# A change to a kernel

A Trainium2 kernel in raw Bass. Each change is traced through the code before it is run; then its result is given, and at the end why.

## The inputs

The reference program's inputs, by name, type and shape:

~~~text
x: float32 [16, 256, 320]
ctx_2048: float32 [16, 256, 512]
fside_S_0: float32 [256]
L0_xattn_Wq: float32 [320, 320]
L0_xattn_Wk: float32 [512, 320]
L0_xattn_Wv: float32 [512, 320]
L0_xattn_Wk_ip: float32 [512, 320]
L0_xattn_Wv_ip: float32 [512, 320]
L0_xattn_Wout: float32 [320, 320]
L0_xattn_bout: float32 [320]
L1_xattn_W_q: float32 [320, 320]
L1_xattn_W_k: float32 [512, 320]
L1_xattn_W_v: float32 [512, 320]
L1_xattn_W_k_ip: float32 [512, 320]
L1_xattn_W_v_ip: float32 [512, 320]
L1_xattn_W_out: float32 [320, 320]
L1_xattn_b_out: float32 [320]
~~~

## The kernel

This version passes the check below. Parts that the changes do not touch are left out, as marked.

~~~python
from contextlib import ExitStack
import concourse.bass as bass
from concourse import mybir
F32 = mybir.dt.float32
F32R = mybir.dt.float32r
I32 = mybir.dt.int32
ALU = mybir.AluOpType
ACT = mybir.ActivationFunctionType
AX = mybir.AxisListType
B, S, C, CD, H, D = 16, 256, 320, 512, 20, 16
T = 256
HG = 4
NGRP = H // HG
SLOT = 32
CK, CC = 112, (0, 112, 208)
TWICE = 3 * CK - C
CO, TWICE_O = (0, 112, 209), 3 * CK - C - 1
MT = [(0, 112), (112, 112), (224, 96)]
OF_GROUP = ((0,), (0, 1), (1,), (1, 2), (2,))
KC = CD // 128
Q_PARTS = (0, 1, 0)
K_PARTS = (0, 0, 1)
KQ, KM = 65, 65
STACKS = 2 * len(Q_PARTS)
LEAD, ROWS = 11, 2
SCALE = float(D) ** -0.5
EPS = 1e-12
ROOT_STEPS, ROOT_SEED = 12, float(0x5f3759df)
NP = 8
S1, G1 = B * H, B * NGRP
T0, T1 = -2 * H, 2 * S1 + 4 * H
NT0, NI0, NV0, TRK0 = 77, T - 77, D + 1, KM + 4
NT, NI, NV, TRK1 = T - 4, 4, D + 6, KM + 2
N2 = NT - 128
NIP = B * NI
NS, NZ = 4, 6
AT0 = dict(q=(-9, -5, -1), k=(-8, -4, 0), spill=(-7, -3, 1), x_in=-22, xts=-14, c_in=-15, cts=-1, tl=2, norm=3, g0=3, tpt=4,
           sem=6, v=(10, 14, 18), xb_in=53, num=44, hst=49, htl=50, om=(64, 67), y=(65, 68), yt=(72, 73), out=69, out_t=74)
AT1 = dict(q=(0, 4, 9), k=(1, 5, 10), spill=(2, 6, 11), x_in=-22, xts=-9, c_in=-15, ctn=-4, cts=-2, v=(6, 8), gr=(12, 13), gl=(13, 14),
           kbd=9, scm=17, vip_in=38, vip=46, cmb=48, rs=((48, 49, 50, 51, 52, 53), (48, 49, 50, 51, 52, 53)), inv=56, f0=60, f2=61, sub=64, tx=65, sum=68, f1=71,
           ptt=72, hst=(74, 76), htl=(75, 77), om=(78, 82), y=(79, 83), out=84, xb_in=66)
NORM, ONCE = -9, -6
ROOTS = tuple(range(2 * H, 2 * H + 32, 4))
FILL0, WV0, WO0 = 4 - H, (-7 - H, -3 - H), -8
WQ_IN, WQ_HI, WQ_LO = S1 - 39, S1 - 35, S1 - 34
WK_IN, WK_HI, WK_LO = S1 - 38, S1 - 33, S1 - 32
WV_IN, WV_HI, WV_LO = S1 - 28, S1 - 24, S1 - 23
WO_IN, WO_HI, WO_LO = S1 + 28, S1 + 32, S1 + 33
MASKS_IN, SMALL, PADS, SEL_IN = S1 - 21, S1 - 19, S1 - 30, S1 - 16
ONES_OF = (S1 - 18, S1 + 2)
def of0(t, off):
    b, r = divmod(t - off, H)
    return b + 1 if r == 0 and 0 <= b + 1 < B else None
def of1(t, off):
    return of0(t - S1, off)
def both(t, off0, off1):
    return [b for b in (of0(t, off0), None if of1(t, off1) is None else B + of1(t, off1)) if b is not None]
def due_group(t, off, lo=0, hi=2 * G1):
    g, r = divmod(t - off, HG)
    return g if r == 0 and lo <= g < hi else None
def stacked(b):
    return 16 * STACKS * b + (16 if b > B else 0)
def mrows(g):
    return 16 * (g // 2 + 1)
class Ring:
    def __init__(self, banks):
        self.banks, self.freed, self.until, self.bank = banks, [None] * len(banks), [T0] * len(banks), {}
    def take(self, key, freed, until, among):
        n = min(range(among), key=lambda i: self.until[i])
        free, self.freed[n], self.until[n] = self.freed[n], freed, until
        self.bank[key] = self.banks[n]
        return self.bank[key], free
def product(e, out, pairs):
    for n, (lhs, rhs) in enumerate(pairs):
        ins = e.matmul(out, lhs, rhs, start=(n == 0), stop=(n == len(pairs) - 1))
    return ins
def product3(e, out, lhs, rhs, cut_l, cut_r, chunks):
    return product(e, out, [(cut_l(lhs[i], c), cut_r(rhs[j], c)) for c in range(chunks) for i, j in ((0, 0), (1, 0), (0, 1))])
def semaphores(nc, ctx, names):
    return {n: ctx.enter_context(nc.semaphore("s_" + n)) for n in names.split()}
def whole(w_dr):
    return w_dr.rearrange("(k p) n -> p k n", p=128)
def build(nc, ctx, a, parts_h, sel_h, rows_h, vall, x1, x1_t, out):
    def tiles(stack):
        def sb(name, shape, dt=F32):
            return stack.enter_context(nc.sbuf_tensor(name, shape, dt))
        def pair(name, shape):
            return sb(name + "H", shape, F32R), sb(name + "L", shape, F32R)
        return sb, pair
    with ExitStack() as raw:
        sb, _ = tiles(raw)
        WQR, WKR, WVR, WOR = ([sb(f"{n}R{i}", [128, k, C]) for i in range(2)] for n, k in (("WQ", 3), ("WK", KC), ("WV", KC), ("WO", 3)))
    sb, pair = tiles(ctx)
    WQ, WK, WV, WO = pair("WQ", [128, 3, C]), pair("WK", [128, KC, C]), pair("WV", [128, KC, C]), pair("WO", [128, 3, C])
    IDENT, MASK, HALF = sb("IDENT", [128, 128]), sb("MASK", [128, 2]), sb("HALF", [128, NIP])
    XT, XTS = sb("XT", [128, 3, S]), pair("XTS", [128, 3, S])
    CT, CTS = sb("CT", [128, KC, T]), pair("CTS", [128, KC, T])
    QKF, PARTS = sb("QKF", [128, 3, 2 * S]), sb("PARTS", [128, 3, 2, 2 * S], F32R)
    QS, KS = sb("QS", [TRK0, H, S], F32R), sb("KS", [TRK0, H, T], F32R)
    MX, MN, NH = sb("MX", [128, 2, 2, 2 * HG]), sb("MN", [128, 2, 2, 4 * HG], F32R), sb("NH", [128, 2, 8 * HG])
    P, PVS = sb("P", [128, NP, 2 * S]), sb("PVS", [128, 2 * S])
    HS, HT, XB = sb("HS", [128, 2, C + 1]), pair("HT", [128, 3, S]), sb("XB", [128, 2, C])
    VB = sb("VB", [128, 2, 2, H, SLOT])
    KIP, RN = sb("KIP", [128, 3, NIP]), sb("RN", [128, 2, NIP])
    ZS = [sb(f"ZS{k}", [128, S]) for k in range(3)]
    with ExitStack() as first:
        sb, pair = tiles(first)
        with ExitStack() as raw:
            WVIR = [raw.enter_context(nc.sbuf_tensor(f"WVIR{i}", [128, KC, C], F32)) for i in range(2)]
        WVI = pair("WVI", [128, KC, C])
        VA, TA, ST = sb("VA", [NT0, 2, H, SLOT]), sb("TA", [128, 2, 2 * S]), sb("ST", [128, 2, 2 * S])
        SN, TMP = sb("SN", [128, 2, 2, NI0]), sb("TMP", [128, 2, 2, NI0])
        G0, TP, TPT, TPM = sb("G0", [NT0, T]), sb("TP", [128, 2, NT0]), sb("TPT", [NT0, S]), sb("TPM", [128, 4, 2])
        ON0 = sb("ON0", [128, 2, 2, 2, H * NV0])
        YT = sb("YT", [128, 3, S])
        R1, IPONE = sb("R1", [128, 2, 2, H]), sb("IPONE", [128, H])
    with ExitStack() as second:
        sb, pair = tiles(second)
        PH, KMASK, KBD = sb("PH", [128, NS, 2 * S], F32R), sb("KMASK", [128, 8, 4]), sb("KBD", [128, 3, 8, 4])
        VMASK, E21 = sb("VMASK", [80, C]), sb("E21", [128, SLOT])
        sb("in_wvi", [128, 32])
        SC, RZ = sb("SC", [128, 3, 2, 80]), sb("RZ", [128, 2, H])
        sb("in_va", [128, 118])
        VIP = sb("VIP", [80, 2, C + 1])
        PM, ZP = sb("PM", [128, 2, 2 * S]), sb("ZP", [128, 2, 2 * S])
        GH, GL = sb("GH", [128, 2, 3, 128], F32R), sb("GL", [128, 2, 3, 128], F32R)
        ZS += [sb(f"ZS{k}", [128, S]) for k in range(3, 5)]
        sb("in_tp", [128, 58])
        ON1, FU, NRM = sb("ON1", [128, 2, 2, H * NV]), sb("FU", [128, 5, 2, 80]), sb("NRM", [128, 4, 2, H])
        PT, FM = sb("PT", [80, S]), sb("FM", [128, 3, 2, H])
    ZS += [PVS[:, S:2 * S]]
    def bank(name):
        return ctx.enter_context(nc.psum_tensor(name, [128, 512], F32))
    NAT = [bank(f"NAT{k}") for k in range(2)]
    TR = [bank(f"TR{k}") for k in range(2)]
    PV = bank("PV")
    ring = Ring([bank(f"MISC{k}") for k in range(2)] + [bank("GP")])
    GP = ring.banks[2]
    def take(key, freed, t, slots=None):
        return ring.take(key, freed, t + (slots or (1.3 if t < S1 else 0.8)), 3 if t < S1 - 2 else 2)
    flat = P[:, :, :].rearrange("p r n -> p (r n)")
    ki_raw, vi_raw = (flat[:, n:n + KC * C].rearrange("p (k n) -> p k n", n=C) for n in (0, KC * C))
    CIP, SQ = (flat[:, n:n + KC * NIP].rearrange("p (k n) -> p k n", n=NIP) for n in (2 * KC * C, 2 * KC * C + KC * NIP))
    ONES, VALL = flat[:, 3072:3200], flat[0:NIP, 3200:3200 + C]
    q = semaphores(nc, ctx, "w_q w_k w_v w_o w_rest sel x_in c_in xn_in spilled0 spilled1 spilled2 stack0 stack1 stack2 stack3 stack4 "
                   "mrow0 mrow1 mxw0 mxw1 store store_t fill clear clear_q w_hi w_lo xt_hi xt_lo ct_hi ct_lo qk qk_f qk_hi qk_lo "
                   "tl tpm texp tp tpt tpts g0 g0s snm sn stm st vm v nat mx nh nm tr sum exp pv pvs ont on "
                   "rec num hs hst ht_hi ht_lo om y yt yts w_cip w_ip once once_s once_q norm rn vall_out "
                   "sel_h clear1 w1_q w1_k w1_v w1_o w1_m w1_hi w1_lo ready pads vfix gr vc gh gl ctn vip_in vip kbd scm sc ph pm gp zp zs "
                   "cmb g0z fill0 nrm fu fexp tx ptt pt")
    FILLS = 6
    block = ctx.enter_context(nc.Block())
    def of_v(b):
        return 3 * min(b, B) + 2 * max(b - B, 0)
    def heads_of(b):
        return ON1[:, b % 2, :, :].rearrange("p a (h s) -> p a h s", s=NV)
    def tr_free(e, s):
        if s >= 2:
            e.wait_ge(q["sum"] if s - 2 < S1 else q["exp"], s - 1)
    def root_step(e, b, n):
        z, y, w = NRM[:, 0, :, :], NRM[:, 1, :, :], NRM[:, 2, :, :]
        if n == 0:
            if b == 0:
                e.wait_ge(q["hs"], B)
                e.wait_ge(q["pv"], G1)
            e.wait_ge(q["on"], G1 + NGRP * (b + 1))
            e.tensor_scalar(z, heads_of(b)[:, :, :, D + 5], 1e-30, None, ALU.max).then_inc(q["nrm"], 1)
# ... lines 168 to 179 left out
    def parts_low(e, b, m):
        mn, w = MT[m][1], S + T if b < B else S + NT
        e.tensor_tensor(PARTS[0:mn, m, 1, 0:w], QKF[0:mn, m, 0:w], PARTS[0:mn, m, 0, 0:w].bitcast(F32), ALU.subtract).then_inc(q["qk_lo"], 1)
    @block.tensor
    def _(e):
        for t in range(T0, T1):
            for off, lo, hi, width in ((HG + 4, 0, G1, 4), (HG + 5, G1, 2 * G1, 2)):
                g = due_group(t, off, lo, hi)
                if g is not None:
                    k, free = take(("on", g), (q["on"], g + 1), t, 0.5)
                    e.wait_ge(*free)
                    e.wait_ge(q["pvs"], g + 1)
                    for i in range(width):
                        ins = e.transpose(k[:, i * 128:(i + 1) * 128], PVS[:, i * 128:(i + 1) * 128], IDENT[:, :])
                    ins.then_inc(q["ont"], 1)
            b = of0(t, AT0["hst"])
            if b is not None:
                for i in range(2):
                    k, free = take(("hst", b, i), (q["ht_lo"], 2 * b + i + 1), t, 1.5 + 0.2 * i)
                    e.wait_ge(*free)
                    if i == 0:
                        e.wait_ge(q["hs"], b + 1)
                    for c, c0 in enumerate(CO):
                        ins = e.transpose(k[0:CK, c * 128:(c + 1) * 128], HS[:, i, c0:c0 + CK], IDENT[:, :])
                    ins.then_inc(q["hst"], 1)
            b = of0(t, AT0["sem"])
# ... lines 206 to 219 left out
            if 0 <= s < 2 * S1:
                b, h = divmod(s, H)
                if s == 0:
                    e.wait_ge(q["w_rest"], 3 * 16)
# ... lines 224 to 322 left out
            for i, off in enumerate(AT1["hst"]):
                b = of1(t, off)
                if b is not None:
                    k, free = take(("hst", B + b, i), (q["ht_lo"], 2 * (B + b) + i + 1), t, 1.4)
# ... lines 327 to 335 left out
            for i in range(2):
                for b in both(t, AT0["om"][i], AT1["om"][i]):
# ... lines 338 to 343 left out
                    e.wait_ge(q["ht_lo"], 2 * b + i + 1)
# ... lines 345 to 384 left out
            if b is not None:
                k, free = take(("tpt", b), (q["tpts"], b + 1), t)
                e.wait_ge(*free)
                if b == 0:
                    e.wait_ge(q["w_rest"], 3 * 16)
# ... lines 390 to 451 left out
    def _(e):
# ... lines 453 to 458 left out
        for t in range(T0, T1):
            g = due_group(t, HG + 4, 0, G1)
            if g is not None:
                b, hg = divmod(g, NGRP)
                if b >= 2 and hg == 0:
                    e.wait_ge(q["hs"], b - 1)
                e.wait_ge(q["ont"], g + 1)
                e.copy(ON0[:, b % 2, :, :, :].rearrange("p v a (h s) -> p (v a) h s", s=NV0)[:, :, HG * hg:HG * hg + HG, :],
                       ring.bank["on", g][:, :].rearrange("p (v h s) -> p v h s", v=4, s=SLOT)[:, :, :, 0:NV0]).then_inc(q["on"], 1)
            g = due_group(t, HG + 5, G1)
            if g is not None:
                b, hg = divmod(g - G1, NGRP)
                if g == G1:
                    e.wait_ge(q["hs"], B)
                if b >= 2 and hg == 0:
                    e.wait_ge(q["tx"], b - 1)
                e.wait_ge(q["ont"], g + 1)
                e.copy(heads_of(b)[:, :, HG * hg:HG * hg + HG, :],
                       ring.bank["on", g][:, 0:256].rearrange("p (v h s) -> p v h s", v=2, s=SLOT)[:, :, :, 0:NV]).then_inc(q["on"], 1)
            b = of0(t, AT0["hst"])
            if b is not None:
                for i in range(2):
                    if b:
                        e.wait_ge(q["om"], 2 * (b - 1) + i + 1)
                    e.wait_ge(q["hst"], 2 * b + i + 1)
                    e.copy(HT[0][0:CK, :, i * 128:(i + 1) * 128],
                           ring.bank["hst", b, i][0:CK, 0:384].rearrange("p (c q) -> p c q", c=3)).then_inc(q["ht_hi"], 1)
            b = of0(t, AT0["sem"])
# ... lines 487 to 512 left out
            for off, lo, hi, width in ((HG + 1, 0, G1, 2 * S), (HG + 3, G1, 2 * G1, S)):
                g = due_group(t, off, lo, hi)
                if g is not None:
                    if g:
                        e.wait_ge(q["ont"], g)
                    e.wait_ge(q["pv"], g + 1)
                    e.copy(PVS[:, 0:width], PV[:, 0:width]).then_inc(q["pvs"], 1)
            for m in range(3):
# ... lines 521 to 540 left out
            if b is not None:
                if b == 0:
                    e.wait_ge(q["store_t"], 48 * B)
                else:
                    e.wait_ge(q["hst"], 2 * (B + b))
                e.wait_ge(q["ptt"], b + 1)
                e.copy(PT[:, :], ring.bank["ptt", b][0:80, 0:S]).then_inc(q["pt"], 1)
            for i in range(2):
                b = of1(t, AT1["hst"][i])
                if b is not None:
                    b += B
                    if b:
                        e.wait_ge(q["om"], 2 * (b - 1) + i + 1)
                    e.wait_ge(q["hst"], 2 * b + i + 1)
                    e.copy(HT[0][0:CK, :, i * 128:(i + 1) * 128],
                           ring.bank["hst", b, i][0:CK, 0:384].rearrange("p (c q) -> p c q", c=3)).then_inc(q["ht_hi"], 1)
# ... lines 557 to 685 left out
    def _(e):
# ... lines 687 to 695 left out
        for t in range(T0, T1):
# ... lines 697 to 700 left out
            for n, off in enumerate(AT1["gl"]):
                b = of1(t, off)
                if b is not None:
# ... lines 704 to 711 left out
                    else:
                        e.tensor_tensor(GL[0:N2, p, 2, 0:N2], k[0:N2, 0:N2], GH[0:N2, p, 2, 0:N2].bitcast(F32), ALU.subtract).then_inc(q["gl"], 1)
            for i in range(2):
                for b in both(t, AT0["htl"], AT1["htl"][i]):
                    if b:
                        e.wait_ge(q["om"], 2 * (b - 1) + i + 1)
                    e.wait_ge(q["ht_hi"], 2 * b + i + 1)
# ... lines 719 to 726 left out
                    e.tensor_tensor(XB[:, i, :], ring.bank["om", b, i][:, 0:C], XB[:, i, :], ALU.add).then_inc(q["y"], 1)
# ... lines 728 to 773 left out
            if b is not None:
                if b == 0:
                    e.wait_ge(q["hs"], B)
                    e.wait_ge(q["pv"], G1)
                else:
                    e.wait_ge(q["tx"], b)
                e.wait_ge(q["on"], G1 + NGRP * (b + 1))
                e.reciprocal(RZ[:, :, :], heads_of(b)[:, :, :, D]).then_inc(q["cmb"], 1)
            F = [FU[:, k, :, :].rearrange("p a (h n) -> p a h n", n=4) for k in range(5)]
            b = of1(t, AT1["inv"])
# ... lines 784 to 788 left out
            if b is not None:
# ... lines 790 to 792 left out
                e.tensor_tensor(F[0], heads_of(b)[:, :, :, D + 1:D + 5], NRM[:, 3, :, :].unsqueeze(3).broadcast_to([128, 2, H, 4]),
                                ALU.mult).then_inc(q["fu"], 1)
            b = of1(t, AT1["f2"])
            if b is not None:
                if b == 0:
                    e.wait_ge(q["store_t"], 48 * B)
# ... lines 799 to 822 left out
            if b is not None:
                e.wait_ge(q["hst"], 2 * (B + b))
# ... lines 825 to 867 left out
            if 0 <= s < S1:
# ... lines 869 to 871 left out
                e.scalar_tensor_tensor(PM[:, s % 2, :], P[:, (S1 + s) % NP, :], 2.0, PH[:, s % NS, :].bitcast(F32), ALU.mult,
                                       ALU.subtract).then_inc(q["pm"], 1)
            b = of0(t, AT0["num"])
            if b is not None:
                if b:
                    e.wait_ge(q["hs"], b)
                e.wait_ge(q["on"], NGRP * (b + 1))
                for v in range(2):
                    e.reciprocal(R1[:, v, :, :], ON0[:, b % 2, v, :, :].rearrange("p a (h s) -> p a h s", s=NV0)[:, :, :, D]).then_inc(q["rec"], 1)
                e.wait_ge(q["rec"], 4 * b + 2)
                for i in range(2):
                    e.tensor_scalar(R1[:, 1, i, :], R1[:, 1, i, :], MASK[:, i:i + 1], None, ALU.mult).then_inc(q["rec"], 1)
# ... lines 884 to 899 left out
            if t == FILL0:
                e.wait_ge(q["fill0"], 2)
                e.memset(VA[:, :, :, D:D + 1], 1.0).then_inc(q["fill"], 1)
                e.wait_ge(q["w_rest"], 3 * 16)
                e.tensor_copy(VB[:, :, 0, :, D], IPONE[:, :].unsqueeze(1).broadcast_to([128, 2, H])).then_inc(q["fill"], 1)
                e.memset(VB[:, :, 1, :, D:D + 1], 1.0).then_inc(q["fill"], 1)
                e.memset(HS[:, :, C:C + 1], 1.0).then_inc(q["fill"], 1)
                e.memset(ONES, 1.0).then_inc(q["fill"], 1)
                e.memset(HALF[:, :], 0.5).then_inc(q["fill"], 1)
            if t == WV0[0]:
                e.wait_ge(q["w_hi"], 2)
# ... lines 911 to 922 left out
                e.tensor_scalar(RN[:, 0, :], RN[:, 1, :], EPS, 2.0, ALU.max, ALU.mult).then_inc(q["rn"], 1)
# ... lines 924 to 939 left out
    def _(e):
# ... lines 941 to 943 left out
        for t in range(T0, T1):
            s = t - 2 - S1
            if 0 <= s < S1:
                if s == 0:
                    e.wait_ge(q["stm"], B)
                if s == NZ - 1:
                    e.wait_ge(q["ont"], G1)
# ... lines 951 to 960 left out
            b = of0(t, AT0["num"])
            if b is not None:
                e.wait_ge(q["rec"], 4 * b + 4)
                for v in range(2):
                    x = ON0[:, b % 2, v, :, :].rearrange("p a (h s) -> p a h s", s=NV0)[:, :, :, 0:D]
                    e.tensor_tensor(x, x, R1[:, v, :, :].unsqueeze(3).broadcast_to([128, 2, H, D]), ALU.mult).then_inc(q["num"], 1)
                o = ON0[:, b % 2, :, :, :].rearrange("p v a (h s) -> p v a h s", s=NV0)
                if b:
                    e.wait_ge(q["hst"], 2 * b)
                e.wait_ge(q["num"], 2 * b + 2)
                e.tensor_tensor(HS[:, :, 0:C].rearrange("p a (h d) -> p a h d", d=D), o[:, 0, :, :, 0:D], o[:, 1, :, :, 0:D],
                                ALU.add).then_inc(q["hs"], 1)
# ... lines 973 to 993 left out
                e.tensor_tensor(SQ, CIP, CIP, ALU.mult).then_inc(q["once_q"], 1)
# ... lines 995 to 998 left out
                    e.tensor_tensor(RN[:, 1, own], RN[:, 0, own], HALF[:, 0:8], ALU.pow).then_inc(q["once_q"], 1)
# ... lines 1000 to 1031 left out
    def _(e):
        def load_x(b):
            for c, c0 in enumerate(CC):
                src = a["x_t"][b, c0:c0 + CK, :] if b < B else x1_t[b - B, c0:c0 + CK, :]
                e.dma_start(XT[0:CK, c, :], src).then_inc(q["x_in"], 16)
        def load_ctx(b):
            e.dma_start(CT[:, :, :], a["ctx_t"][b % B].rearrange("(k q) t -> q k t", q=128)).then_inc(q["c_in"], 16)
        def load_rows(dst, w, sem):
            for c, c0 in enumerate(CC):
                e.dma_start(dst[TWICE * (c // 2):CK, c, :], w[c0 + TWICE * (c // 2):c0 + CK, :]).then_inc(sem, 16)
        def load_out(dst, w, bias, sem):
            for c, c0 in enumerate(CC):
                e.dma_start(dst[TWICE_O * (c // 2):CK - c // 2, c, :], w[c0 + TWICE * (c // 2):c0 + CK, :]).then_inc(sem, 16)
            e.dma_start(dst[CK - 1:CK, 2, :], bias).then_inc(sem, 16)
        def spill(b, m):
            m0, mn = MT[m]
            e.wait_ge(q["qk_lo"], 3 * b + m + 1)
            for i in range(2):
                e.dma_start(parts_h[b % 2, i, :, m0:m0 + mn, :].rearrange("j r t -> r j t"),
                            PARTS[0:mn, m, :, i * S:(i + 1) * S].bitcast(F32)).then_inc(q[f"spilled{m}"], 16)
        def stack(b, hg):
            h0, h1 = HG * hg, HG * hg + HG
            for r in range(len(Q_PARTS)):
                for i, dst, parts in ((0, QS, Q_PARTS), (1, KS, K_PARTS)):
                    e.dma_start(dst[16 * r:16 * r + 16, h0:h1, :].bitcast(F32),
                                parts_h[b % 2, i, parts[r], D * h0:D * h1, :].rearrange("(h d) t -> d h t", d=D)).then_inc(q[f"stack{hg}"], 16)
# ... lines 1058 to 1063 left out
        e.dma_start(MASK[:, :], a["mask"]).then_inc(q["w_rest"], 16)
        e.dma_start(IPONE[:, :], a["ip_rows"]).then_inc(q["w_rest"], 16)
        e.dma_start(sel_h[0:4, :], a["sel0"]).then_inc(q["sel_h"], 16)
        e.dma_start(sel_h[4:6, :], a["sel1"]).then_inc(q["sel_h"], 16)
        e.dma_start(WVR[1][:, :, :], whole(a["L0_xattn_Wv"])).then_inc(q["w_v"], 16)
        e.dma_start(WVIR[1][:, :, :], whole(a["L0_xattn_Wv_ip"])).then_inc(q["w_v"], 16)
# ... lines 1070 to 1079 left out
        for t in range(T0, T1):
# ... lines 1081 to 1095 left out
            if g is not None:
# ... lines 1097 to 1102 left out
                if b == B:
                    e.dma_start(KS[KM:TRK1, HG * hg:HG * hg + HG, :].bitcast(F32),
                                sel_h[4:6, :].unsqueeze(1).broadcast_to([2, HG, T])).then_inc(q[f"stack{hg}"], 16)
            for m in range(3):
                for b in both(t, AT0["spill"][m], AT1["spill"][m]):
# ... lines 1108 to 1115 left out
            if b is not None:
                if b < 2:
                    e.wait_ge(q["ready"], 4)
                if b:
                    e.wait_ge(q["vip"], b)
                if b >= 2:
                    e.wait_ge(q["hst"], 2 * (B + b - 1))
# ... lines 1123 to 1185 left out
        for hg in range(NGRP):
            e.wait_ge(q[f"stack{hg}"], stacked(2 * B))
def program(nc, a, out):
    x1 = nc.dram_tensor("x1", (B, S, C), F32, kind="Internal").ap()
    x1_t = nc.dram_tensor("x1_t", (B, C, S), F32, kind="Internal").ap()
    parts = nc.dram_tensor("qk_parts", (2, 2, 2, C, S), F32, kind="Internal").ap()
    sel = nc.dram_tensor("row_sel", (6, T), F32, kind="Internal").ap()
    rows = nc.dram_tensor("max_rows", (2, 32, 128), F32, kind="Internal").ap()
    vall = nc.dram_tensor("v_ip", (B * 4, C), F32, kind="Internal").ap()
    with ExitStack() as ctx:
        build(nc, ctx, a, parts, sel, rows, vall, x1, x1_t, out)
def kernel(**inputs):
    import numpy as np
    import concourse.bacc as _bacc
    from concourse.bass_utils import run_bass_kernel_spmd as _run
    arr = {k: np.ascontiguousarray(v) for k, v in inputs.items()}
    ctx2048 = arr.pop("ctx_2048")
    arr["x_t"] = np.ascontiguousarray(arr["x"].transpose(0, 2, 1))
    arr["ctx_t"] = np.ascontiguousarray(ctx2048.transpose(0, 2, 1))
    arr["ctx_ip_t"] = np.ascontiguousarray(ctx2048[:, -4:, :].transpose(2, 0, 1).reshape(CD, B * 4))
    arr["bias0"] = np.ascontiguousarray(arr.pop("L0_xattn_bout").reshape(1, C))
    arr["bias1"] = np.ascontiguousarray(arr.pop("L1_xattn_b_out").reshape(1, C))
    arr["ident"] = np.eye(128, dtype=np.float32)
    for n, nt in ((0, 77), (1, T - 4)):
        s = np.zeros((2, 2 - n, T), np.float32)
        s[:, 0, :nt] = 1
        if n == 0:
            s[:, 1, nt:] = 1
        arr[f"sel{n}"] = s.reshape(-1, T)
    arr["ip_rows"] = np.repeat((np.arange(128) >= 77).astype(np.float32)[:, None], H, axis=1)
    arr["mask"] = np.ascontiguousarray(arr.pop("fside_S_0").reshape(2, 128).T)
    arr["kmask"] = np.ascontiguousarray(np.repeat((np.arange(128)[:, None] // D == np.arange(8)[None, :])
                                                  .astype(np.float32)[:, :, None], 4, axis=2))
    arr["vmask"] = (np.arange(80)[:, None] // 4 == np.arange(C)[None, :] // D).astype(np.float32)
    nc = _bacc.Bacc("TRN2", target_bir_lowering=False, num_devices=1)
    arrays, args = {}, {}
    for name, v in arr.items():
        arrays[f"in_{name}"] = v
        args[name] = nc.dram_tensor(f"in_{name}", v.shape, mybir.dt.from_np(v.dtype), kind="ExternalInput").ap()
    out = nc.dram_tensor("out_0", (B, S, C), F32, kind="ExternalOutput").ap()
    program(nc, args, out)
    r = _run(nc, [arrays], core_ids=[0])
    return r.results[0]["out_0"]
~~~

## The check

Each version is built for the chip and then run in the instruction-level simulator with its race detector on. The run must end, and the outputs must be finite and agree with the reference within bounds. A version can fail by a data race, a semaphore race, a deadlock, NaN or inf, wrong values, a read of memory that it has not written, or a refusal by the build. The simulator fills memory that was never written with NaN and refuses most reads of bytes that still belong to an earlier tile. The race detector takes semaphore waits and drains, with what follows from them, as order. Queue order serves between TensorE's matmuls and transposes, except in the row-tile case below; on another engine it does not order a compute instruction's write after an earlier compute instruction's read, whatever the distance. It also counts as data races, when nothing orders them, two engines on one PSUM bank and 32-partition quadrant, reads included; two matmuls from different row tiles of one tiling mode into one bank and quadrant; and two Pool instructions in which different Q7 cores both read or both write the same 16 partitions, the cores being counted from each operand's start partition. A wait on an engine's compute instruction covers its earlier compute instructions. Most reads of SBUF or PSUM bytes last written under another tensor's name are refused, padding included.

## Change 1, to the kernel above

~~~diff
--- before.py
+++ after.py
@@ -35,7 +35,7 @@
 NIP = B * NI
 NS, NZ = 4, 6
 AT0 = dict(q=(-9, -5, -1), k=(-8, -4, 0), spill=(-7, -3, 1), x_in=-22, xts=-14, c_in=-15, cts=-1, tl=2, norm=3, g0=3, tpt=4,
-           sem=6, v=(10, 14, 18), xb_in=53, num=44, hst=49, htl=50, om=(64, 67), y=(65, 68), yt=(72, 73), out=69, out_t=74)
+           sem=6, v=(10, 14, 18), xb_in=53, pv_out=HG + 2, sum_in=46, rec=48, rs_out=50, rows_in=(52, 54, 56), mul=(54, 56, 58), hi=(55, 57, 59), lo=(56, 58, 60), om=(64, 67), y=(65, 68), yt=(72, 73), out=69, out_t=74)
 AT1 = dict(q=(0, 4, 9), k=(1, 5, 10), spill=(2, 6, 11), x_in=-22, xts=-9, c_in=-15, ctn=-4, cts=-2, v=(6, 8), gr=(12, 13), gl=(13, 14),
            kbd=9, scm=17, vip_in=38, vip=46, cmb=48, rs=((48, 49, 50, 51, 52, 53), (48, 49, 50, 51, 52, 53)), inv=56, f0=60, f2=61, sub=64, tx=65, sum=68, f1=71,
            ptt=72, hst=(74, 76), htl=(75, 77), om=(78, 82), y=(79, 83), out=84, xb_in=66)
@@ -80,7 +80,7 @@
     return {n: ctx.enter_context(nc.semaphore("s_" + n)) for n in names.split()}
 def whole(w_dr):
     return w_dr.rearrange("(k p) n -> p k n", p=128)
-def build(nc, ctx, a, parts_h, sel_h, rows_h, vall, x1, x1_t, out):
+def build(nc, ctx, a, parts_h, sel_h, rows_h, vall, pv_h, sums_h, x1, x1_t, out):
     def tiles(stack):
         def sb(name, shape, dt=F32):
             return stack.enter_context(nc.sbuf_tensor(name, shape, dt))
@@ -92,7 +92,7 @@
         WQR, WKR, WVR, WOR = ([sb(f"{n}R{i}", [128, k, C]) for i in range(2)] for n, k in (("WQ", 3), ("WK", KC), ("WV", KC), ("WO", 3)))
     sb, pair = tiles(ctx)
     WQ, WK, WV, WO = pair("WQ", [128, 3, C]), pair("WK", [128, KC, C]), pair("WV", [128, KC, C]), pair("WO", [128, 3, C])
-    IDENT, MASK, HALF = sb("IDENT", [128, 128]), sb("MASK", [128, 2]), sb("HALF", [128, NIP])
+    IDENT, MASK, HALF = sb("IDENT", [128, 128]), sb("MASK", [128, 2]), sb("HALF", [128, 8])
     XT, XTS = sb("XT", [128, 3, S]), pair("XTS", [128, 3, S])
     CT, CTS = sb("CT", [128, KC, T]), pair("CTS", [128, KC, T])
     QKF, PARTS = sb("QKF", [128, 3, 2 * S]), sb("PARTS", [128, 3, 2, 2 * S], F32R)
@@ -111,9 +111,10 @@
         VA, TA, ST = sb("VA", [NT0, 2, H, SLOT]), sb("TA", [128, 2, 2 * S]), sb("ST", [128, 2, 2 * S])
         SN, TMP = sb("SN", [128, 2, 2, NI0]), sb("TMP", [128, 2, 2, NI0])
         G0, TP, TPT, TPM = sb("G0", [NT0, T]), sb("TP", [128, 2, NT0]), sb("TPT", [NT0, S]), sb("TPM", [128, 4, 2])
-        ON0 = sb("ON0", [128, 2, 2, 2, H * NV0])
-        YT = sb("YT", [128, 3, S])
-        R1, IPONE = sb("R1", [128, 2, 2, H]), sb("IPONE", [128, H])
+        sb("in_on1", [128, 1392])
+        SUMS, MASKR = sb("SUMS", [80, 2, 128]), sb("MASKR", [80, 128])
+        OT, RB = sb("OT", [CK, 2, 2 * S]), sb("RB", [CK, 2, 2 * S])
+        YT, IPONE = sb("YT", [128, 3, S]), sb("IPONE", [128, H])
     with ExitStack() as second:
         sb, pair = tiles(second)
         PH, KMASK, KBD = sb("PH", [128, NS, 2 * S], F32R), sb("KMASK", [128, 8, 4]), sb("KBD", [128, 3, 8, 4])
@@ -126,7 +127,7 @@
         GH, GL = sb("GH", [128, 2, 3, 128], F32R), sb("GL", [128, 2, 3, 128], F32R)
         ZS += [sb(f"ZS{k}", [128, S]) for k in range(3, 5)]
         sb("in_tp", [128, 58])
-        ON1, FU, NRM = sb("ON1", [128, 2, 2, H * NV]), sb("FU", [128, 5, 2, 80]), sb("NRM", [128, 4, 2, H])
+        ON1, NRM, FU = sb("ON1", [128, 2, 2, H * NV]), sb("NRM", [128, 4, 2, H]), sb("FU", [128, 5, 2, 80])
         PT, FM = sb("PT", [80, S]), sb("FM", [128, 3, 2, H])
     ZS += [PVS[:, S:2 * S]]
     def bank(name):
@@ -145,13 +146,15 @@
     q = semaphores(nc, ctx, "w_q w_k w_v w_o w_rest sel x_in c_in xn_in spilled0 spilled1 spilled2 stack0 stack1 stack2 stack3 stack4 "
                    "mrow0 mrow1 mxw0 mxw1 store store_t fill clear clear_q w_hi w_lo xt_hi xt_lo ct_hi ct_lo qk qk_f qk_hi qk_lo "
                    "tl tpm texp tp tpt tpts g0 g0s snm sn stm st vm v nat mx nh nm tr sum exp pv pvs ont on "
-                   "rec num hs hst ht_hi ht_lo om y yt yts w_cip w_ip once once_s once_q norm rn vall_out "
+                   "rec pv_out sum_in rs_out rows_in0 rows_in1 num hst ht_hi ht_lo om y yt yts w_cip w_ip once once_s once_q norm rn vall_out "
                    "sel_h clear1 w1_q w1_k w1_v w1_o w1_m w1_hi w1_lo ready pads vfix gr vc gh gl ctn vip_in vip kbd scm sc ph pm gp zp zs "
                    "cmb g0z fill0 nrm fu fexp tx ptt pt")
-    FILLS = 6
+    FILLS, PV_OUTS = 8, HG * 16
     block = ctx.enter_context(nc.Block())
     def of_v(b):
         return 3 * min(b, B) + 2 * max(b - B, 0)
+    def of_ht(b, i):
+        return 3 * b + 3 if b < B else 3 * B + 2 * (b - B) + i + 1
     def heads_of(b):
         return ON1[:, b % 2, :, :].rearrange("p a (h s) -> p a h s", s=NV)
     def tr_free(e, s):
@@ -161,9 +164,9 @@
         z, y, w = NRM[:, 0, :, :], NRM[:, 1, :, :], NRM[:, 2, :, :]
         if n == 0:
             if b == 0:
-                e.wait_ge(q["hs"], B)
+                e.wait_ge(q["ht_lo"], 3 * B)
                 e.wait_ge(q["pv"], G1)
-            e.wait_ge(q["on"], G1 + NGRP * (b + 1))
+            e.wait_ge(q["on"], NGRP * (b + 1))
             e.tensor_scalar(z, heads_of(b)[:, :, :, D + 5], 1e-30, None, ALU.max).then_inc(q["nrm"], 1)
             return
         e.wait_ge(q["nrm"], ROOT_STEPS * b + n)
@@ -183,25 +186,14 @@
     @block.tensor
     def _(e):
         for t in range(T0, T1):
-            for off, lo, hi, width in ((HG + 4, 0, G1, 4), (HG + 5, G1, 2 * G1, 2)):
-                g = due_group(t, off, lo, hi)
-                if g is not None:
-                    k, free = take(("on", g), (q["on"], g + 1), t, 0.5)
-                    e.wait_ge(*free)
-                    e.wait_ge(q["pvs"], g + 1)
-                    for i in range(width):
-                        ins = e.transpose(k[:, i * 128:(i + 1) * 128], PVS[:, i * 128:(i + 1) * 128], IDENT[:, :])
-                    ins.then_inc(q["ont"], 1)
-            b = of0(t, AT0["hst"])
-            if b is not None:
+            g = due_group(t, HG + 5, G1)
+            if g is not None:
+                k, free = take(("on", g), (q["on"], g - G1 + 1), t, 0.5)
+                e.wait_ge(*free)
+                e.wait_ge(q["pvs"], g + 1)
                 for i in range(2):
-                    k, free = take(("hst", b, i), (q["ht_lo"], 2 * b + i + 1), t, 1.5 + 0.2 * i)
-                    e.wait_ge(*free)
-                    if i == 0:
-                        e.wait_ge(q["hs"], b + 1)
-                    for c, c0 in enumerate(CO):
-                        ins = e.transpose(k[0:CK, c * 128:(c + 1) * 128], HS[:, i, c0:c0 + CK], IDENT[:, :])
-                    ins.then_inc(q["hst"], 1)
+                    ins = e.transpose(k[:, i * 128:(i + 1) * 128], PVS[:, i * 128:(i + 1) * 128], IDENT[:, :])
+                ins.then_inc(q["ont"], 1)
             b = of0(t, AT0["sem"])
             if b is not None:
                 k, free = take(("sn", b), (q["sn"], b + 1), t, 0.6)
@@ -220,7 +212,7 @@
             if 0 <= s < 2 * S1:
                 b, h = divmod(s, H)
                 if s == 0:
-                    e.wait_ge(q["w_rest"], 3 * 16)
+                    e.wait_ge(q["w_rest"], 4 * 16)
                     e.wait_ge(q["clear"], 3)
                     e.wait_ge(q["clear_q"], 1)
                 if h % HG == 0:
@@ -323,7 +315,7 @@
             for i, off in enumerate(AT1["hst"]):
                 b = of1(t, off)
                 if b is not None:
-                    k, free = take(("hst", B + b, i), (q["ht_lo"], 2 * (B + b) + i + 1), t, 1.4)
+                    k, free = take(("hst", B + b, i), (q["ht_lo"], of_ht(B + b, i)), t, 1.4)
                     e.wait_ge(*free)
                     if i == 0:
                         e.wait_ge(q["tx"], b + 1)
@@ -341,7 +333,7 @@
                         e.wait_ge(q["w_lo"], 4)
                     if i == 0 and b == B:
                         e.wait_ge(q["w1_lo"], 4)
-                    e.wait_ge(q["ht_lo"], 2 * b + i + 1)
+                    e.wait_ge(q["ht_lo"], of_ht(b, i))
                     product3(e, k[:, 0:C], HT, WO, lambda x, c: x[0:CK, c, i * 128:(i + 1) * 128],
                              lambda w, c: w[0:CK, c, :], 3).then_inc(q["om"], 1)
             for i, off in enumerate(AT0["yt"]):
@@ -386,7 +378,7 @@
                 k, free = take(("tpt", b), (q["tpts"], b + 1), t)
                 e.wait_ge(*free)
                 if b == 0:
-                    e.wait_ge(q["w_rest"], 3 * 16)
+                    e.wait_ge(q["w_rest"], 4 * 16)
                 e.wait_ge(q["tp"], b + 1)
                 for i in range(2):
                     ins = e.transpose(k[0:NT0, i * 128:(i + 1) * 128], TP[:, i, :], IDENT[:, :])
@@ -457,32 +449,28 @@
         for c in range(3):
             e.copy(XTS[0][0:CK, c, :], XT[0:CK, c, :]).then_inc(q["xt_hi"], 1)
         for t in range(T0, T1):
-            g = due_group(t, HG + 4, 0, G1)
-            if g is not None:
-                b, hg = divmod(g, NGRP)
-                if b >= 2 and hg == 0:
-                    e.wait_ge(q["hs"], b - 1)
-                e.wait_ge(q["ont"], g + 1)
-                e.copy(ON0[:, b % 2, :, :, :].rearrange("p v a (h s) -> p (v a) h s", s=NV0)[:, :, HG * hg:HG * hg + HG, :],
-                       ring.bank["on", g][:, :].rearrange("p (v h s) -> p v h s", v=4, s=SLOT)[:, :, :, 0:NV0]).then_inc(q["on"], 1)
             g = due_group(t, HG + 5, G1)
             if g is not None:
                 b, hg = divmod(g - G1, NGRP)
-                if g == G1:
-                    e.wait_ge(q["hs"], B)
+                if b == 1 and hg == 0:
+                    e.wait_ge(q["ht_lo"], 3 * B)
+                    e.wait_ge(q["rs_out"], 16 * B)
                 if b >= 2 and hg == 0:
                     e.wait_ge(q["tx"], b - 1)
-                e.wait_ge(q["ont"], g + 1)
+                e.wait_ge(q["ont"], g - G1 + 1)
                 e.copy(heads_of(b)[:, :, HG * hg:HG * hg + HG, :],
                        ring.bank["on", g][:, 0:256].rearrange("p (v h s) -> p v h s", v=2, s=SLOT)[:, :, :, 0:NV]).then_inc(q["on"], 1)
-            b = of0(t, AT0["hst"])
-            if b is not None:
-                for i in range(2):
-                    if b:
-                        e.wait_ge(q["om"], 2 * (b - 1) + i + 1)
-                    e.wait_ge(q["hst"], 2 * b + i + 1)
-                    e.copy(HT[0][0:CK, :, i * 128:(i + 1) * 128],
-                           ring.bank["hst", b, i][0:CK, 0:384].rearrange("p (c q) -> p c q", c=3)).then_inc(q["ht_hi"], 1)
+            for c, off in enumerate(AT0["hi"]):
+                b = of0(t, off)
+                if b is not None:
+                    n, w = 3 * b + c, CK - c // 2
+                    if c == 0:
+                        if b:
+                            e.wait_ge(q["om"], 2 * b)
+                        else:
+                            e.wait_ge(q["fill"], FILLS)
+                    e.wait_ge(q["num"], 2 * n + 2)
+                    e.copy(HT[0][0:w, c, :], OT[0:w, n % 2, 0:S]).then_inc(q["ht_hi"], 1)
             b = of0(t, AT0["sem"])
             if b is not None:
                 if b >= 2:
@@ -513,8 +501,10 @@
             for off, lo, hi, width in ((HG + 1, 0, G1, 2 * S), (HG + 3, G1, 2 * G1, S)):
                 g = due_group(t, off, lo, hi)
                 if g is not None:
-                    if g:
-                        e.wait_ge(q["ont"], g)
+                    if 0 < g <= G1:
+                        e.wait_ge(q["pv_out"], PV_OUTS * g)
+                    elif g:
+                        e.wait_ge(q["ont"], g - G1)
                     e.wait_ge(q["pv"], g + 1)
                     e.copy(PVS[:, 0:width], PV[:, 0:width]).then_inc(q["pvs"], 1)
             for m in range(3):
@@ -542,18 +532,16 @@
                 if b == 0:
                     e.wait_ge(q["store_t"], 48 * B)
                 else:
-                    e.wait_ge(q["hst"], 2 * (B + b))
+                    e.wait_ge(q["hst"], 2 * b)
                 e.wait_ge(q["ptt"], b + 1)
                 e.copy(PT[:, :], ring.bank["ptt", b][0:80, 0:S]).then_inc(q["pt"], 1)
             for i in range(2):
                 b = of1(t, AT1["hst"][i])
                 if b is not None:
-                    b += B
-                    if b:
-                        e.wait_ge(q["om"], 2 * (b - 1) + i + 1)
+                    e.wait_ge(q["om"], 2 * (B + b - 1) + i + 1)
                     e.wait_ge(q["hst"], 2 * b + i + 1)
                     e.copy(HT[0][0:CK, :, i * 128:(i + 1) * 128],
-                           ring.bank["hst", b, i][0:CK, 0:384].rearrange("p (c q) -> p c q", c=3)).then_inc(q["ht_hi"], 1)
+                           ring.bank["hst", B + b, i][0:CK, 0:384].rearrange("p (c q) -> p c q", c=3)).then_inc(q["ht_hi"], 1)
             for i, off in enumerate(AT0["yt"]):
                 b = of0(t, off)
                 if b is not None:
@@ -711,11 +699,20 @@
                                                ALU.subtract).then_inc(q["gl"], 1)
                     else:
                         e.tensor_tensor(GL[0:N2, p, 2, 0:N2], k[0:N2, 0:N2], GH[0:N2, p, 2, 0:N2].bitcast(F32), ALU.subtract).then_inc(q["gl"], 1)
+            for c, off in enumerate(AT0["lo"]):
+                b = of0(t, off)
+                if b is not None:
+                    n, w = 3 * b + c, CK - c // 2
+                    if b and c == 0:
+                        e.wait_ge(q["om"], 2 * b)
+                    e.wait_ge(q["ht_hi"], n + 1)
+                    e.tensor_tensor(HT[1][0:w, c, :], OT[0:w, n % 2, 0:S], HT[0][0:w, c, :].bitcast(F32), ALU.subtract).then_inc(q["ht_lo"], 1)
             for i in range(2):
-                for b in both(t, AT0["htl"], AT1["htl"][i]):
-                    if b:
-                        e.wait_ge(q["om"], 2 * (b - 1) + i + 1)
-                    e.wait_ge(q["ht_hi"], 2 * b + i + 1)
+                b = of1(t, AT1["htl"][i])
+                if b is not None:
+                    b += B
+                    e.wait_ge(q["om"], 2 * (b - 1) + i + 1)
+                    e.wait_ge(q["ht_hi"], of_ht(b, i))
                     e.tensor_tensor(HT[1][0:CK, :, i * 128:(i + 1) * 128],
                                     ring.bank["hst", b, i][0:CK, 0:384].rearrange("p (c q) -> p c q", c=3),
                                     HT[0][0:CK, :, i * 128:(i + 1) * 128].bitcast(F32), ALU.subtract).then_inc(q["ht_lo"], 1)
@@ -773,11 +770,10 @@
             b = of1(t, AT1["cmb"])
             if b is not None:
                 if b == 0:
-                    e.wait_ge(q["hs"], B)
                     e.wait_ge(q["pv"], G1)
                 else:
                     e.wait_ge(q["tx"], b)
-                e.wait_ge(q["on"], G1 + NGRP * (b + 1))
+                e.wait_ge(q["on"], NGRP * (b + 1))
                 e.reciprocal(RZ[:, :, :], heads_of(b)[:, :, :, D]).then_inc(q["cmb"], 1)
             F = [FU[:, k, :, :].rearrange("p a (h n) -> p a h n", n=4) for k in range(5)]
             b = of1(t, AT1["inv"])
@@ -821,7 +817,8 @@
                                            ALU.mult, ALU.mult).then_inc(q["fu"], 1)
             b = of1(t, AT1["tx"])
             if b is not None:
-                e.wait_ge(q["hst"], 2 * (B + b))
+                if b:
+                    e.wait_ge(q["hst"], 2 * b)
                 e.tensor_tensor(HS[:, :, 0:C].rearrange("p a (h d) -> p a h d", d=D), heads_of(b)[:, :, :, 0:D],
                                 RZ[:, :, :].unsqueeze(3).broadcast_to([128, 2, H, D]), ALU.mult).then_inc(q["tx"], 1)
             b = of1(t, AT1["kbd"])
@@ -871,16 +868,16 @@
                 e.wait_ge(q["ph"], s + 1)
                 e.scalar_tensor_tensor(PM[:, s % 2, :], P[:, (S1 + s) % NP, :], 2.0, PH[:, s % NS, :].bitcast(F32), ALU.mult,
                                        ALU.subtract).then_inc(q["pm"], 1)
-            b = of0(t, AT0["num"])
-            if b is not None:
-                if b:
-                    e.wait_ge(q["hs"], b)
-                e.wait_ge(q["on"], NGRP * (b + 1))
-                for v in range(2):
-                    e.reciprocal(R1[:, v, :, :], ON0[:, b % 2, v, :, :].rearrange("p a (h s) -> p a h s", s=NV0)[:, :, :, D]).then_inc(q["rec"], 1)
-                e.wait_ge(q["rec"], 4 * b + 2)
-                for i in range(2):
-                    e.tensor_scalar(R1[:, 1, i, :], R1[:, 1, i, :], MASK[:, i:i + 1], None, ALU.mult).then_inc(q["rec"], 1)
+            b = of0(t, AT0["rec"])
+            if b is not None:
+                if b == 0:
+                    e.wait_ge(q["w_rest"], 4 * 16)
+                e.wait_ge(q["sum_in"], 16 * (b + 1))
+                if b:
+                    e.wait_ge(q["rs_out"], 16 * b)
+                e.reciprocal(SUMS[:, 1, :], SUMS[:, 0, :]).then_inc(q["rec"], 1)
+                e.wait_ge(q["rec"], 2 * b + 1)
+                e.tensor_tensor(SUMS[:, 1, :], SUMS[:, 1, :], MASKR[:, :], ALU.mult).then_inc(q["rec"], 1)
             b = of0(t, AT0["tl"])
             if b is not None:
                 lg = ring.bank["tl", b][:, 0:2 * NT0].rearrange("p (a t) -> p a t", a=2)
@@ -900,10 +897,12 @@
             if t == FILL0:
                 e.wait_ge(q["fill0"], 2)
                 e.memset(VA[:, :, :, D:D + 1], 1.0).then_inc(q["fill"], 1)
-                e.wait_ge(q["w_rest"], 3 * 16)
+                e.wait_ge(q["w_rest"], 4 * 16)
                 e.tensor_copy(VB[:, :, 0, :, D], IPONE[:, :].unsqueeze(1).broadcast_to([128, 2, H])).then_inc(q["fill"], 1)
                 e.memset(VB[:, :, 1, :, D:D + 1], 1.0).then_inc(q["fill"], 1)
                 e.memset(HS[:, :, C:C + 1], 1.0).then_inc(q["fill"], 1)
+                e.memset(HT[0][96:CK, 2, :].bitcast(F32), 1.0).then_inc(q["fill"], 1)
+                e.memset(HT[1][96:CK, 2, :].bitcast(F32), 0.0).then_inc(q["fill"], 1)
                 e.memset(ONES, 1.0).then_inc(q["fill"], 1)
                 e.memset(HALF[:, :], 0.5).then_inc(q["fill"], 1)
             if t == WV0[0]:
@@ -947,7 +946,7 @@
                 if s == 0:
                     e.wait_ge(q["stm"], B)
                 if s == NZ - 1:
-                    e.wait_ge(q["ont"], G1)
+                    e.wait_ge(q["pv_out"], PV_OUTS * G1)
                 if s >= NZ:
                     e.wait_ge(q["pv"], G1 + (s - NZ) // HG + 1)
                 e.wait_ge(q["zp"], s + 1)
@@ -958,18 +957,15 @@
                         continue
                     e.wait_ge(q["qk_hi"], 3 * b + m + 1)
                     parts_low(e, b, m)
-            b = of0(t, AT0["num"])
-            if b is not None:
-                e.wait_ge(q["rec"], 4 * b + 4)
-                for v in range(2):
-                    x = ON0[:, b % 2, v, :, :].rearrange("p a (h s) -> p a h s", s=NV0)[:, :, :, 0:D]
-                    e.tensor_tensor(x, x, R1[:, v, :, :].unsqueeze(3).broadcast_to([128, 2, H, D]), ALU.mult).then_inc(q["num"], 1)
-                o = ON0[:, b % 2, :, :, :].rearrange("p v a (h s) -> p v a h s", s=NV0)
-                if b:
-                    e.wait_ge(q["hst"], 2 * b)
-                e.wait_ge(q["num"], 2 * b + 2)
-                e.tensor_tensor(HS[:, :, 0:C].rearrange("p a (h d) -> p a h d", d=D), o[:, 0, :, :, 0:D], o[:, 1, :, :, 0:D],
-                                ALU.add).then_inc(q["hs"], 1)
+            for c, off in enumerate(AT0["mul"]):
+                b = of0(t, off)
+                if b is not None:
+                    n, w = 3 * b + c, CK - c // 2
+                    o = OT[0:w, n % 2, :]
+                    e.wait_ge(q[f"rows_in{n % 2}"], 32 * (n // 2 + 1))
+                    e.tensor_tensor(o, o, RB[0:w, n % 2, :], ALU.mult).then_inc(q["num"], 1)
+                    e.wait_ge(q["num"], 2 * n + 1)
+                    e.tensor_tensor(o[:, 0:S], o[:, 0:S], o[:, S:2 * S], ALU.add).then_inc(q["num"], 1)
             for c in range(3):
                 for b in both(t, AT0["xts"] + c, AT1["xts"] + c):
                     if b == 0:
@@ -1063,6 +1059,7 @@
         e.dma_start(IDENT[:, :], a["ident"]).then_inc(q["w_rest"], 16)
         e.dma_start(MASK[:, :], a["mask"]).then_inc(q["w_rest"], 16)
         e.dma_start(IPONE[:, :], a["ip_rows"]).then_inc(q["w_rest"], 16)
+        e.dma_start(MASKR[:, :], a["mask_rows"]).then_inc(q["w_rest"], 16)
         e.dma_start(sel_h[0:4, :], a["sel0"]).then_inc(q["sel_h"], 16)
         e.dma_start(sel_h[4:6, :], a["sel1"]).then_inc(q["sel_h"], 16)
         e.dma_start(WVR[1][:, :, :], whole(a["L0_xattn_Wv"])).then_inc(q["w_v"], 16)
@@ -1103,6 +1100,36 @@
                 if b == B:
                     e.dma_start(KS[KM:TRK1, HG * hg:HG * hg + HG, :].bitcast(F32),
                                 sel_h[4:6, :].unsqueeze(1).broadcast_to([2, HG, T])).then_inc(q[f"stack{hg}"], 16)
+            g = due_group(t, AT0["pv_out"], 0, G1)
+            if g is not None:
+                b, hg = divmod(g, NGRP)
+                if b >= 2 and hg == 0:
+                    e.wait_ge(q["ht_lo"], 3 * (b - 1))
+                e.wait_ge(q["pvs"], g + 1)
+                for j in range(HG):
+                    e.dma_start(pv_h[b % 2, HG * hg + j], PVS[SLOT * j:SLOT * j + D + 1, :]).then_inc(q["pv_out"], 16)
+            b = of0(t, AT0["sum_in"])
+            if b is not None:
+                e.wait_ge(q["pv_out"], PV_OUTS * NGRP * (b + 1))
+                if b:
+                    e.wait_ge(q["rec"], 2 * b)
+                e.dma_start(SUMS[:, 0, :], pv_h[b % 2, :, D, :].rearrange("h (k n) -> h k n", k=4)).then_inc(q["sum_in"], 16)
+            b = of0(t, AT0["rs_out"])
+            if b is not None:
+                e.wait_ge(q["rec"], 2 * b + 2)
+                e.dma_start(sums_h[b % 2], SUMS[:, 1, :]).then_inc(q["rs_out"], 16)
+            for c, off in enumerate(AT0["rows_in"]):
+                b = of0(t, off)
+                if b is not None:
+                    n, h0, h1, p0 = 3 * b + c, (0, 7, 14)[c], (7, 14, H)[c], (0, 0, TWICE_O)[c]
+                    rows = D * (h1 - h0)
+                    if n >= 2:
+                        e.wait_ge(q["ht_lo"], n - 1)
+                    if c == 0:
+                        e.wait_ge(q["rs_out"], 16 * (b + 1))
+                    e.dma_start(OT[p0:p0 + rows, n % 2, :], pv_h[b % 2, h0:h1, 0:D, :]).then_inc(q[f"rows_in{n % 2}"], 16)
+                    e.dma_start(RB[p0:p0 + rows, n % 2, :], sums_h[b % 2, 4 * h0:4 * h1, :].rearrange("(h k) n -> h (k n)", k=4).unsqueeze(1)
+                                .broadcast_to([h1 - h0, D, 2 * S])).then_inc(q[f"rows_in{n % 2}"], 16)
             for m in range(3):
                 for b in both(t, AT0["spill"][m], AT1["spill"][m]):
                     if b >= 2:
@@ -1119,7 +1146,7 @@
                 if b:
                     e.wait_ge(q["vip"], b)
                 if b >= 2:
-                    e.wait_ge(q["hst"], 2 * (B + b - 1))
+                    e.wait_ge(q["hst"], 2 * (b - 1))
                 e.dma_start(VIP[:, b % 2, 0:C], vall[NI * b:NI * b + NI, :].unsqueeze(0).broadcast_to([H, NI, C])).then_inc(q["vip_in"], 16)
             b = of0(t, AT0["xb_in"])
             if b is not None:
@@ -1192,8 +1219,10 @@
     sel = nc.dram_tensor("row_sel", (6, T), F32, kind="Internal").ap()
     rows = nc.dram_tensor("max_rows", (2, 32, 128), F32, kind="Internal").ap()
     vall = nc.dram_tensor("v_ip", (B * 4, C), F32, kind="Internal").ap()
+    pv = nc.dram_tensor("head_rows", (2, H, D + 1, 2 * S), F32, kind="Internal").ap()
+    sums = nc.dram_tensor("head_sums", (2, 4 * H, 128), F32, kind="Internal").ap()
     with ExitStack() as ctx:
-        build(nc, ctx, a, parts, sel, rows, vall, x1, x1_t, out)
+        build(nc, ctx, a, parts, sel, rows, vall, pv, sums, x1, x1_t, out)
 def kernel(**inputs):
     import numpy as np
     import concourse.bacc as _bacc
@@ -1213,6 +1242,7 @@
             s[:, 1, nt:] = 1
         arr[f"sel{n}"] = s.reshape(-1, T)
     arr["ip_rows"] = np.repeat((np.arange(128) >= 77).astype(np.float32)[:, None], H, axis=1)
+    arr["mask_rows"] = np.ascontiguousarray(np.tile(np.concatenate([np.ones((2, 128), np.float32), arr["fside_S_0"].reshape(2, 128)]), (H, 1)))
     arr["mask"] = np.ascontiguousarray(arr.pop("fside_S_0").reshape(2, 128).T)
     arr["kmask"] = np.ascontiguousarray(np.repeat((np.arange(128)[:, None] // D == np.arange(8)[None, :])
                                                   .astype(np.float32)[:, :, None], 4, axis=2))
~~~

### Trace

1. Hunks in order.
   - AT0: drops `hst`, `htl` and layer-0 `num=44`; adds `pv_out`, `sum_in`, `rec`, `rs_out`, `rows_in`, `mul`, `hi`, `lo`.
   - `build`: takes DRAM `pv_h`, `sums_h`. HALF shrinks to 8 columns.
   - `first`: drops ON0, R1; adds pad `in_on1`, SUMS, MASKR, OT, RB. `second`: NRM and FU swap.
   - Semaphores: `hs` goes; `pv_out sum_in rs_out rows_in0 rows_in1` come. FILLS is 8; `of_ht` is new.
   - `root_step`, PE, ScalarE: layer-0 transposes and copies go; `ont`, `on`, `hst` count layer 1 only; `hi` added.
   - VectorE: `lo`, new `rec`, two HT memsets. Pool: `mul`. Sync: four DMA groups, MASKR load. Host: `mask_rows`.

2. Space, bytes per partition. The `ctx` tiles: weights 35840; IDENT, MASK, HALF 512+8+32; XT and XTS 9216; CT and CTS 12288; QKF and PARTS 18432; QS and KS 40960; MX, MN, NH 640; P and PVS 18432; HS, HT, XB 11272; VB 10240; KIP and RN 1280; ZS 3072. Sum 162224.
   `first`: 10240 + 5120 + 8192 + 5728 + 1024 + 616 + 1024 + 32 = 31976, then 5568, 1024, 512, 4096, 4096, 3072, 80: 50424. Total 212648. The Trainium skill's SBUF page leaves about 208 KiB (about 212,800) after the descriptor scratch, so less than 200 bytes remain. Rounding tiles up to 64 bytes would add 280.

3. Do tiles of `second` hit live tiles of `first`? With NS=4, PH is 8192 and the running sum puts ON1 at 31976..39016 (slot 0 to 35496), NRM to 39656, FU to 42856, PT to 43880, FM to 44360. In `first`, `in_on1` is 31976..37544, SUMS to 38568, MASKR to 39080, OT to 43176, RB to 47272.
   - ON1 slot 0 lies wholly in the pad, so its first copy needs no wait.
   - Slot 1 meets SUMS and MASKR: `if b == 1 and hg == 0` waits `ht_lo` 3·B and `rs_out` 16·B, covering their readers, the DMA included.
   - NRM meets MASKR and OT: root step 0 waits `ht_lo` 48, after the last `lo`. The rest of `root_step` is left out.
   - FU meets OT; its printed F[0] write uses NRM, hence follows the roots, though the waits before it are left out.
   - PT waits `store_t` 48·B, behind every layer-0 output product. FM meets RB; the `f2` branch has that wait, its body is left out.

4. Is dropping `hs` at `cmb` safe? RZ (12160..12320) lies in VA, whose readers are covered by `pv` ≥ G1; `on` ≥ NGRP·(b+1) now matches a count that starts at layer 1. Closed.

5. Does the sync queue wait for its own later work? `of0` returns quotient+1, so offset off runs batch b at t = off + 20(b-1). Then `sum_in`(b) is at 20b+26, `rec` 28, `rs_out` 30, `rows_in` 32/34/36, `mul` 34/36/38, `hi` 35/37/39, `lo` 36/38/40. `pv_out` for g=5b is at 20b+6.
   For b=2, t=46 waits `ht_lo` ≥ 3; batch 0's rows were issued at 32..36. For b=15, t=306 waits 42, from rows issued by 296. `rows_in` c=2 at 36 waits for `lo` c=0, which needs the rows issued at 32. No printed cycle.

6. Can `pv_out` counts be met by the wrong DMAs? Each group adds 4·16=64. `e.wait_ge(q["pv_out"], PV_OUTS * g)` precedes the PVS copy of g, and group g's DMAs wait `pvs` ≥ g+1, so one group is in flight. At g=1 the wait is 64; at g=80 it is 5120, all of layer 0; from g=81 it is `ont` ≥ g-80. `sum_in` at 320(b+1) is unambiguous, and Pool's PVS half as ZS waits 5120.

7. `rows_in{n%2}`: two DMAs of 16 per use, wait 32·(n//2+1). n=0: 32; n=2: 64; n=47: 768 on slot 1. The next use follows `ht_lo` ≥ n-1, thus `lo` of n-2, which follows its `hi` and `mul`. `sum_in` waits `rec` 2b, and the reciprocal waits `rs_out` 16b before rewriting SUMS[:,1]. The second `rec` waits 2b+1 for its in-place input.

8. DRAM reuse: `pv_h[b%2]` is rewritten after `ht_lo` 3(b-1), so both readers of b-2 have finished. `sums_h[b%2]` follows the same wait on sync. Reads of new data follow full counts of `pv_out` and `rs_out`; the Trainium skill's DMA page says that queue order alone would not do.

9. Unwritten rows? Chunk 2 fills OT and RB rows 15..110, and `mul` takes 0..110. For n=2, slot 0 rows 0..14 hold n=0's finite values; for n=5, slot 1 holds n=3's. `load_out` loads weights from row 15; HS's overlapping columns were multiplied there before, so zero pads are what makes the earlier sum right, their writing being left out. Pool's n=2 write over old rows follows `ht_lo` ≥ 1 through the row DMA.

10. Bias row: `hi` and `lo` write rows 0..110 of chunk 2; the memsets leave row 111 as 1.0 and 0.0. They start at partition 96. `hi` b=0 waits all 8 fills, and `lo` follows `ht_hi`. Counting the FILL0 branch gives exactly 8 increments.

11. Values: heads 0..6, 7..13, 14..19 give 112, 112, 96 rows, matching columns 0, 112, 224. SUMS row 4h+k takes columns 128k; `mask_rows` repeats [1,1,m0,m1], so v=0 is unmasked and v=1 masked. RB repeats (k n) over D. The 80-row destination against [20,4,128] is legal in form, as VIP's load has it.

12. Counts of HT: `of_ht` is 3b+3 in layer 0, 48+2(b-16)+i+1 in layer 1, matching three then two increments. For layer 1, `hst` 2b+i+1 and `om` 2(B+b-1)+i+1 agree. `hi` and `lo` wait `om` 2b before overwriting HT. `tx` waits `hst` 2b for b>0; HS has no layer-0 reader now.

13. Engines: Pool touches only SBUF; VectorE's two inputs start at partition 0. PSUM ring keys ("on", g) and ("hst", B+b, i) match their readers, with free counts g-G1+1 and `of_ht`. The handover of GP to its later use is left out. MASKR's load raises `w_rest` to 64, and the three printed waits follow.

14. No printed fault remains. The riskiest new access is ON1 over SUMS and MASKR, closed by the `b == 1` waits on `ht_lo` and `rs_out` together with the pad under slot 0. Next are the few spare bytes. The forecast is a pass, with remaining doubt in the omitted lines.

Verdict before the run: it passes the check (chance of passing: 82 in 100).

### Result

The version passed the check. It also gave the right result on a Trainium2 chip.

## Why change 1 passed

A near version failed with a semaphore race:

~~~text
SemaphoreRace: SP (I-30355) increments semaphore 165:s_rows_in from 32 to 48 and is not ordered after Pool (I-28375)'s wait for it >= 32, which can be met by SP (I-30340) (incremented it to 16), SP (I-30341) (incremented it to 32) and also by SP (I-30341) (incremented it to 32) and this update: on hardware the wait may pass after either.
~~~

From that version to this one (the hunks that bear on the fault; 5 others are left out):

~~~diff
--- before.py
+++ after.py
@@ -151,5 +147,5 @@
                    "mrow0 mrow1 mxw0 mxw1 store store_t fill clear clear_q w_hi w_lo xt_hi xt_lo ct_hi ct_lo qk qk_f qk_hi qk_lo "
                    "tl tpm texp tp tpt tpts g0 g0s snm sn stm st vm v nat mx nh nm tr sum exp pv pvs ont on "
-                   "rec pv_out sum_in rs_out rows_in num hst ht_hi ht_lo om y yt yts w_cip w_ip once once_s once_q norm rn vall_out "
+                   "rec pv_out sum_in rs_out rows_in0 rows_in1 num hst ht_hi ht_lo om y yt yts w_cip w_ip once once_s once_q norm rn vall_out "
                    "sel_h clear1 w1_q w1_k w1_v w1_o w1_m w1_hi w1_lo ready pads vfix gr vc gh gl ctn vip_in vip kbd scm sc ph pm gp zp zs "
                    "cmb g0z fill0 nrm fu fexp tx ptt pt")
@@ -966,5 +963,5 @@
                     n, w = 3 * b + c, CK - c // 2
                     o = OT[0:w, n % 2, :]
-                    e.wait_ge(q["rows_in"], 32 * (n + 1))
+                    e.wait_ge(q[f"rows_in{n % 2}"], 32 * (n // 2 + 1))
                     e.tensor_tensor(o, o, RB[0:w, n % 2, :], ALU.mult).then_inc(q["num"], 1)
                     e.wait_ge(q["num"], 2 * n + 1)
@@ -1131,7 +1128,7 @@
                     if c == 0:
                         e.wait_ge(q["rs_out"], 16 * (b + 1))
-                    e.dma_start(OT[p0:p0 + rows, n % 2, :], pv_h[b % 2, h0:h1, 0:D, :]).then_inc(q["rows_in"], 16)
+                    e.dma_start(OT[p0:p0 + rows, n % 2, :], pv_h[b % 2, h0:h1, 0:D, :]).then_inc(q[f"rows_in{n % 2}"], 16)
                     e.dma_start(RB[p0:p0 + rows, n % 2, :], sums_h[b % 2, 4 * h0:4 * h1, :].rearrange("(h k) n -> h (k n)", k=4).unsqueeze(1)
-                                .broadcast_to([h1 - h0, D, 2 * S])).then_inc(q["rows_in"], 16)
+                                .broadcast_to([h1 - h0, D, 2 * S])).then_inc(q[f"rows_in{n % 2}"], 16)
             for m in range(3):
                 for b in both(t, AT0["spill"][m], AT1["spill"][m]):
~~~

The likeliest place to break was the count for the row loads. Chunk n=1 is issued with no wait in its branch, because `if n >= 2:` guards the `ht_lo` wait and `if c == 0:` the `rs_out` wait, so its two DMAs can be in flight together with those of n=0.

In the near version all chunks raised one `rows_in`, and Pool's wait for n=0 was `32 * (n + 1)` = 32. The message shows increments to 16 and 32, then I-30355 going from 32 to 48, unordered after Pool's wait for 32. By the values, these are the two loads of n=0 and the first of n=1. A load of n=1 could then stand in for one of n=0, and the multiply could read OT or RB too early.

Here `rows_in{n % 2}` gives n=1 its own semaphore. The next increment of `rows_in0` comes with n=2, after `ht_lo` ≥ 1: `lo` of n=0 follows `hi`, which waits `num` ≥ 2, and Pool raises that only after its wait for 32.

The rule is in the message, and the Trainium skill's DMA page says the same: two DMAs in flight on one semaphore can pass a wait early, so use one per in-flight slot.

The trace in hindsight. Step 7 decided it: 32 for n=0, 64 for n=2 and 768 for n=47 recount correctly, and "The next use follows `ht_lo` ≥ n-1" is the line that orders the reuse. It did not mention that n=1 is issued unguarded.

The sum of 212648 bytes, with less than 200 to spare, recounts, and the build accepted it. Step 3 (`root_step`, the waits before F[0], the `f2` body), step 9 (writing of the zero pads) and step 13 (GP's handover) rested on left-out lines; the simulator pass settles these for the checker, and the chip run showed a right result.

To carry over. When a change loads alternating buffers by DMA and lets the next buffer's load start before the consumer has waited for the first, check that each in-flight slot has its own semaphore, and that a slot's next increments are issued only after something that follows the consumer's wait or the increments that this wait counts.
